# A change to a kernel

A Trainium2 kernel in Tile for eight cores. Each change is traced through the code before it is run; then its result is given, and at the end why.

## The inputs

From the reference program:

~~~python
kernel_name = 'mk_adaln_d1_jaxref_r4_11f3d8'
~~~

The reference program's inputs, by name, type and shape, before any split over the cores:

~~~text
L0_attn_hidden_states: bfloat16 [4, 1024, 512]
L0_attn_q_w: bfloat16 [512, 512]
L0_attn_q_b: bfloat16 [512]
L0_attn_k_w: bfloat16 [32, 512]
L0_attn_k_b: bfloat16 [32]
L0_attn_v_w: bfloat16 [32, 512]
L0_attn_v_b: bfloat16 [32]
L0_attn_o_w: bfloat16 [512, 512]
L0_attn_o_b: bfloat16 [512]
L0_ffn_SU_ug: bfloat16 [512]
L0_ffn_SU_dp: bfloat16 [2048]
L0_ffn_Wscale_ug: bfloat16 [4096]
L0_ffn_Wscale_dp: bfloat16 [512]
L0_ffn_W_up: bfloat16 [2048, 512]
L0_ffn_W_gate: bfloat16 [2048, 512]
L0_ffn_W_down: bfloat16 [512, 2048]
L0_c: bfloat16 [4, 512]
L0_wmod: bfloat16 [512, 3072]
~~~

## The kernel

This version passes the check below.

~~~python
import math
from contextlib import ExitStack
import ml_dtypes
import numpy as np
import concourse.bass as bass
from concourse import mybir
BF = mybir.dt.bfloat16
F32 = mybir.dt.float32
AF = mybir.ActivationFunctionType
OP = mybir.AluOpType
AX = mybir.AxisListType
def input_shard_spec():
    ab = ("core_a", "core_b")
    abh = ("core_a", "core_b", "hbm")
    return {
        "L0_attn_hidden_states": (ab, None, None),
        "L0_wmod": (None, abh),
        "L0_ffn_W_up": (abh, None),
        "L0_ffn_W_gate": (abh, None),
        "L0_ffn_W_down": (abh, None),
    }
def _had(n):
    h = np.array([[1.0]])
    while h.shape[0] < n:
        h = np.block([[h, h], [h, -h]])
    return h
def _consts():
    ident = np.eye(128)
    h128 = _had(128)
    a4 = np.zeros((128, 128))
    h4 = _had(4)
    for i in range(32):
        for c in range(4):
            for c2 in range(4):
                a4[i * 4 + c, c2 * 32 + i] = h4[c, c2]
    a16 = np.zeros((128, 128))
    h16 = _had(16)
    for d in range(8):
        for c in range(16):
            for c2 in range(16):
                a16[d * 16 + c, c2 * 8 + d] = h16[c, c2]
    k = np.arange(128)
    tri = (k[:, None] <= k[None, :]).astype(np.float64)
    return np.concatenate([ident, h128, a4, a16, tri], axis=1).astype(ml_dtypes.bfloat16)
def _flags():
    f = np.zeros((2, 128, 4))
    for p in range(2):
        for s in range(4):
            f[p, :, s] = 1.0 if (s % 2 == 1) == (p == 0) else 0.0
    return f.astype(ml_dtypes.bfloat16)
OWN = ([0, 3, 4, 7], [1, 2, 5, 6])
def kernel(tc, ins, outs):
    nc = tc.nc
    x_in = ins["L0_attn_hidden_states"]
    out = outs[0]
    pid = nc.partition_id()
    par = pid % 2
    cst_d = nc.inline_tensor(_consts(), name="cst_tab")
    flg_d = nc.inline_tensor(_flags(), name="flg_tab")
    with (
        ExitStack() as stack,
        tc.sbuf_pool(name="w", bufs=1) as P,
        tc.sbuf_pool(name="work", bufs=2) as W,
        tc.psum_pool(name="pS", bufs=2) as PS,
        tc.psum_pool(name="pA", bufs=1) as PA,
        tc.psum_pool(name="pM", bufs=3) as PM,
    ):
        def mm(name, dtype=F32, shape=None):
            return PM.tile(shape or [128, 512], dtype, name=name, tag="mm")
        cst = P.tile([128, 640], BF, name="cst")
        ident = cst[:, 0:128]
        h128 = cst[:, 128:256]
        a4 = cst[:, 256:384]
        a16 = cst[:, 384:512]
        tri = cst[:, 512:640]
        crow = P.tile([4, 512], BF, name="crow")
        wm = P.tile([128, 4, 384], BF, name="wm")
        xo = P.tile([128, 4, 512], BF, name="xo")
        xt = P.tile([128, 4, 512], BF, name="xt")
        kvw = P.tile([64, 512], BF, name="kvw")
        qw = P.tile([128, 4, 512], BF, name="qw", tag="t4")
        NR = 65
        rows = P.tile([NR, 128], BF, name="rows")
        vbr = P.tile([1, 32], BF, name="vbr")
        flg = P.tile([128, 4], BF, name="flg")
        raw = P.tile([128, 3, 8, 128], BF, name="raw", tag="t6")
        ow = P.tile([128, 4, 512], BF, name="ow")
        modx = P.tile([128, 8, 8], F32, name="modx")
        wug = [P.tile([128, 8, 2, 4, 128], BF, name=f"wug{h}") for h in range(2)]
        wdn = P.tile([128, 8, 16, 64], BF, name="wdn")
        gat = [P.tile([128, 8, 512], BF, name=f"gat{s}") for s in range(4)]
        cc = stack.enter_context(tc.collective(
            replica_groups=[list(range(8))],
            shared_outs=[modx[:], wug[0][:], wug[1][:], wdn[:]] + [g[:] for g in gat], sems=8))
        stack.enter_context(tc.manual_schedule(engines={
            mybir.EngineType.PE, mybir.EngineType.Activation, mybir.EngineType.DVE,
            mybir.EngineType.Pool, mybir.EngineType.SP}))
        ones = P.tile([128, 128], BF, name="ones")
        nc.vector.memset(ones[:], 1.0)
        warm = P.tile([128, 8], F32, name="warm")
        nc.scalar.activation(warm[:], ones[:, 0:8], AF.Tanh)
        mine_mod = P.tile([128, 8, 8], F32, name="mine_mod")
        nc.vector.memset(mine_mod[:], 0.0)
        vx = P.tile([128, 8, 33], BF, name="vx")
        vm = P.tile([128, 4, 33], BF, name="vm")
        nc.vector.memset(vx[:, :, 32:33], 1.0)
        mhalf = P.tile([128, 4], F32, name="mhalf")
        nc.vector.memset(mhalf[:], -0.5)
        own_t = [par, 3 - par, par + 4, 7 - par]
        oth_t = [1 - par, par + 2, 5 - par, par + 6]
        nc.sync.dma_start(out=crow[:], in_=ins["L0_c"][:, :])
        nc.sync.dma_start(out=cst[:], in_=cst_d[:, :])
        nc.sync.dma_start(out=wm[:], in_=ins["L0_wmod"].rearrange("(k p) n -> p k n", p=128))
        for s in range(4):
            nc.sync.dma_start(out=xo[:, s, :], in_=x_in[0, bass.ds(own_t[s] * 128, 128), :])
        nc.sync.dma_start(out=kvw[0:32, :], in_=ins["L0_attn_k_w"][:, :])
        nc.sync.dma_start(out=kvw[32:64, :], in_=ins["L0_attn_v_w"][:, :])
        nc.sync.dma_start(out=qw[:], in_=ins["L0_attn_q_w"].rearrange("(k p) n -> p k n", p=128))
        def raw_src(n):
            return ins[n][:, :].flatten().rearrange("(g q p) -> q g p", q=128, p=128)
        r0 = 0
        for n, k in (("L0_attn_q_b", 4), ("L0_ffn_SU_ug", 4), ("L0_ffn_SU_dp", 16), ("L0_attn_o_b", 4),
                     ("L0_ffn_Wscale_dp", 4), ("L0_ffn_Wscale_ug", 32)):
            q = nc.sync if k == 32 or n == "L0_ffn_SU_dp" else nc.gpsimd
            q.dma_start(out=rows[r0:r0 + k, :], in_=ins[n].rearrange("(c p) -> c p", p=128))
            r0 += k
        kb_row = ins["L0_attn_k_b"].rearrange("(o n) -> o n", o=1)
        nc.gpsimd.dma_start(out=rows[64:65, :].rearrange("o (g n) -> o g n", g=4),
                            in_=kb_row.unsqueeze(1).to_broadcast([1, 4, 32]))
        nc.sync.dma_start(out=vbr[:], in_=ins["L0_attn_v_b"].rearrange("(o n) -> o n", o=1))
        for s in range(4):
            nc.sync.dma_start(out=xt[:, s, :], in_=x_in[0, bass.ds(oth_t[s] * 128, 128), :])
        for h in range(2):
            for i, n in enumerate(("L0_ffn_W_up", "L0_ffn_W_gate")):
                nc.sync.dma_start(out=raw[:, i, 4 * h:4 * h + 4, :], in_=raw_src(n)[:, 4 * h:4 * h + 4, :])
        nc.sync.dma_start(out=raw[:, 2, :, :], in_=raw_src("L0_ffn_W_down"))
        nc.sync.dma_start(out=ow[:], in_=ins["L0_attn_o_w"].rearrange("(k p) n -> p k n", p=128))
        nc.sync.dma_start(out=flg[:], in_=flg_d[bass.ds(par, 1), :, :].rearrange("o p f -> p (o f)"))
        pcT = mm("pcT", BF, [128, 4, 4])
        for k in range(4):
            nc.tensor.transpose(pcT[:, k, :], crow[:, 128 * k:128 * k + 128], ident[0:4, 0:4])
        cth = P.tile([128, 4, 4], F32, name="cth")
        nc.scalar.activation(cth[:], pcT[:], AF.Tanh, scale=0.5)
        csT = P.tile([128, 4, 4, 2], BF, name="csT")
        nc.vector.scalar_tensor_tensor(csT[:], cth[:].unsqueeze(3).to_broadcast([128, 4, 4, 2]), 1.0,
                                       pcT[:].unsqueeze(3).to_broadcast([128, 4, 4, 2]), OP.add, OP.mult)
        pmod = mm("pmod", shape=[128, 3, 8])
        for j in range(3):
            for k in range(4):
                nc.tensor.matmul(pmod[:, j, :], wm[:, k, 128 * j:128 * j + 128], csT[:, k, :, :],
                                 start=(k == 0), stop=(k == 3))
        modc = P.tile([128, 24], F32, name="modc")
        SA, CA, GA, SB, CB, GB = (4 * v for v in range(6))
        class LN:
            def __init__(self, n):
                self.n = n
                self.mv = W.tile([128, 4, 2], F32, name="mv", bufs=3)
                self.rs = W.tile([128, 4], F32, name="rs", bufs=3)
                self.nm = W.tile([128, 4], F32, name="nm", bufs=3)
            def stat(self, i, src):
                st = W.tile([128, 6], F32, name="st", bufs=4)
                nc.vector.bn_stats(st[:], src)
                nc.vector.bn_aggr(self.mv[:, i, :], st[:])
            def root(self, a, b):
                ve = W.tile([128, 4], F32, name="ve", bufs=3)
                nc.vector.tensor_scalar(ve[:, a:b], self.mv[:, a:b, 1], 1e-5, 0.0, OP.add, OP.add)
                nc.gpsimd.tensor_tensor(out=self.rs[:, a:b], in0=ve[:, a:b], in1=mhalf[:, a:b], op=OP.pow)
            def neg(self, a, b):
                nc.vector.scalar_tensor_tensor(self.nm[:, a:b], self.mv[:, a:b, 0], -1.0, self.rs[:, a:b],
                                               OP.mult, OP.mult)
            def act(self, i, dst, src):
                nc.scalar.activation(dst, src, AF.Identity, bias=self.nm[:, i:i + 1], scale=self.rs[:, i:i + 1])
            def dve(self, i, dst, src):
                nc.vector.tensor_scalar(dst, src, self.mv[:, i, 0:1], self.rs[:, i:i + 1], OP.subtract, OP.mult)
        xn = P.tile([128, 8, 512], BF, name="xn", tag="t8a")
        hT = P.tile([128, 4, 1024], BF, name="hT", tag="t8b")
        lo, lt = LN(4), LN(4)
        lo.stat(0, xo[:, 0, :])
        nc.vector.tensor_scalar(mine_mod[:, :, 0:3], pmod[:].rearrange("p j s -> p s j"), 0.5, 0.0, OP.mult, OP.add)
        inc = cc.remote_dma_broadcast_einops(modx[:], mine_mod[:], remote_sem=cc.sems[0],
                                             rearrange="R p S f -> S p R f")
        cc.wait_inc(cc.sems[0], inc, acquire=[modx[:]])
        lo.stat(1, xo[:, 1, :])
        lo.root(0, 2)
        lo.stat(2, xo[:, 2, :])
        lo.stat(3, xo[:, 3, :])
        lo.root(2, 4)
        lo.dve(0, xn[:, 0, :], xo[:, 0, :])
        lo.dve(1, xn[:, 1, :], xo[:, 1, :])
        lo.dve(2, xn[:, 2, :], xo[:, 2, :])
        lo.dve(3, xn[:, 3, :], xo[:, 3, :])
        def heat(n):
            dum = mm("dum")
            for _ in range(n):
                nc.tensor.matmul(dum[:], ones[:], cst[:, 0:512], start=True, stop=True)
        qwT = P.tile([128, 4, 512], BF, name="qwT")
        kwT = P.tile([128, 4, 4, 32], BF, name="kwT")
        vwT = P.tile([128, 4, 32], BF, name="vwT")
        def qw_t(k):
            pt = mm("ptq", BF, [128, 1024])
            for o in range(4):
                nc.tensor.transpose(pt[:, 128 * o:128 * o + 128], qw[:, o, 128 * k:128 * k + 128], ident)
            nc.scalar.copy(qwT[:, k, :], pt[:, 0:512])
        heat(5)
        pk = mm("pk", BF, [128, 1024])
        for k in range(4):
            nc.tensor.transpose(pk[:, 64 * k:64 * k + 64], kvw[:, 128 * k:128 * k + 128], ident[0:64, 0:64])
        pkv = pk[:, 0:256].rearrange("p (k t f) -> p k t f", k=4, t=2)
        nc.scalar.copy(vwT[:], pkv[:, :, 1, :])
        nc.scalar.copy(kwT[:], pkv[:, :, 0, :].unsqueeze(2).to_broadcast([128, 4, 4, 32]))
        heat(3)
        for k in range(4):
            qw_t(k)
        prow = mm("prow", BF, [128, 1024])
        nc.tensor.transpose(prow[:, 0:NR], rows[:], ident[0:NR, 0:NR])
        cols = P.tile([128, NR], F32, name="cols")
        pvb = PA.tile([128, 32], F32, name="pvb", tag="pa")
        nc.tensor.matmul(pvb[:], ones[0:1, :], vbr[:], start=True, stop=True)
        vbb = P.tile([128, 32], F32, name="vbb")
        lt.stat(0, xt[:, 0, :])
        nc.vector.tensor_copy(out=cols[:], in_=prow[:, 0:NR])
        QB, SUG, SDP, OB, WSD, WSU, WSG, KB = 0, 4, 8, 24, 28, 32, 48, 64
        nc.vector.tensor_copy(out=vbb[:], in_=pvb[:])
        mine_dn = P.tile([128, 16, 64], BF, name="mine_dn")
        mine_ug = [P.tile([128, 2, 4, 128], BF, name=f"mine_ug{h}") for h in range(2)]
        def prep_ug(h):
            for i in range(2):
                p1 = mm("p1", shape=[128, 4, 128])
                for g in range(4):
                    nc.tensor.matmul(p1[:, g, :], raw[:, i, 4 * h + g, :], a4, start=True, stop=True)
                s1 = W.tile([128, 4, 4, 32], BF, name="s1")
                s1v, p1v = s1[:].rearrange("p c g i -> p g c i"), p1[:].rearrange("p g (c i) -> p g c i", c=4)
                if h == 0:
                    nc.scalar.copy(s1v, p1v)
                else:
                    nc.vector.tensor_copy(out=s1v, in_=p1v)
                yield
                p2 = mm("p2", shape=[128, 4, 128])
                nc.tensor.matmul(p2[:], h128, s1[:], start=True, stop=True)
                nc.vector.tensor_tensor(out=mine_ug[h][:, i, :, :], in0=p2[:],
                                        in1=sus[:, 0:4].unsqueeze(2).to_broadcast([128, 4, 128]), op=OP.mult)
                yield
            inc = cc.remote_dma_broadcast_einops(
                wug[h][:].rearrange("p r a c n -> p r (a c n)"), mine_ug[h][:].rearrange("p a c n -> p (a c n)"),
                remote_sem=cc.sems[1 + h], repeat="R p f -> S p R f")
            cc.wait_inc(cc.sems[1 + h], inc, acquire=[wug[h][:]])
            yield
        def prep_dn():
            for g4 in range(2):
                p1 = mm("p1", shape=[128, 4, 128])
                for g in range(4):
                    nc.tensor.matmul(p1[:, g, :], raw[:, 2, 4 * g4 + g, :], a16, start=True, stop=True)
                s1d = W.tile([128, 4, 128], BF, name="s1d")
                nc.vector.tensor_copy(out=s1d[:], in_=p1[:])
                yield
                p3 = mm("p3", shape=[128, 4, 16, 8])
                nc.tensor.matmul(p3[:], h128, s1d[:], start=True, stop=True)
                nc.vector.tensor_tensor(
                    out=mine_dn[:].rearrange("p c (g d) -> p g c d", d=8)[:, 4 * g4:4 * g4 + 4, :, :],
                    in0=p3[:],
                    in1=sus[:, 4:20].unsqueeze(1).unsqueeze(3).to_broadcast([128, 4, 16, 8]), op=OP.mult)
                yield
            inc = cc.remote_dma_broadcast_einops(
                wdn[:].rearrange("p r c n -> p r (c n)"), mine_dn[:].rearrange("p c n -> p (c n)"),
                remote_sem=cc.sems[3], repeat="R p f -> S p R f")
            cc.wait_inc(cc.sems[3], inc, acquire=[wdn[:]])
            yield
        qT = P.tile([128, 4, 512], BF, name="qT")
        kT = P.tile([128, 1024], BF, name="kT")
        def xn_t(half):
            pts = [PS.tile([128, 2, 512], BF, name="pth", tag="ps") for _ in range(2)]
            for s in range(4):
                for c in range(4):
                    nc.tensor.transpose(pts[c // 2][:, c % 2, 128 * s:128 * s + 128],
                                        xn[:, 4 * half + s, 128 * c:128 * c + 128], ident)
            return pts
        def h_evac(half, pts, act):
            for ch in range(4):
                dst, src = hT[:, ch, 512 * half:512 * half + 512], pts[ch // 2][:, ch % 2, :]
                if (ch < 2) == act:
                    if act:
                        nc.scalar.activation(dst, src, AF.Identity, bias=modc[:, SA + ch:SA + ch + 1],
                                             scale=modc[:, CA + ch:CA + ch + 1])
                    else:
                        nc.vector.tensor_scalar(dst, src, modc[:, CA + ch:CA + ch + 1],
                                                modc[:, SA + ch:SA + ch + 1], OP.mult, OP.add)
        def k_proj(half):
            pkk = PA.tile([128, 512], F32, name="pkk", tag="pa")
            for k in range(4):
                nc.tensor.matmul(pkk[:], kwT[:, k, :, :], hT[:, k, 512 * half:512 * half + 512],
                                 start=(k == 0), stop=(k == 3))
            yield
            nc.vector.tensor_scalar(kT[:, 512 * half:512 * half + 512], pkk[:], cols[:, KB:KB + 1], 0.0, OP.add, OP.add)
            yield
        def v_proj(half):
            pv = PA.tile([128, 4, 32], F32, name="pv", tag="pa")
            for s in range(4):
                for k in range(4):
                    t0 = 512 * half + 128 * s
                    nc.tensor.matmul(pv[:, s, :], hT[:, k, t0:t0 + 128], vwT[:, k, :], start=(k == 0), stop=(k == 3))
            nc.vector.tensor_tensor(out=vx[:, 4 * half:4 * half + 4, 0:32], in0=pv[:],
                                    in1=vbb[:].unsqueeze(1).to_broadcast([128, 4, 32]), op=OP.add)
        def q_proj(f):
            pq = mm("pq")
            for k in range(4):
                nc.tensor.matmul(pq[:], qwT[:, k, 128 * f:128 * f + 128], hT[:, k, 0:512],
                                 start=(k == 0), stop=(k == 3))
            nc.scalar.activation(qT[:, f, :], pq[:], AF.Identity, bias=cols[:, f:f + 1], scale=1.0)
        gates = P.tile([128, 2, 4], F32, name="gates")
        sgh = P.tile([128, 16], F32, name="sgh")
        wprod = P.tile([128, 16], F32, name="wprod")
        brow = P.tile([128, 2, 4], F32, name="brow")
        pt0 = xn_t(0)
        nc.vector.tensor_copy(out=modc[:].rearrange("p (r j) -> p r j", j=3), in_=modx[:, :, 0:3])
        for v in (CA, CB):
            nc.vector.tensor_scalar(modc[:, v:v + 4], modc[:, v:v + 4], 1.0, 0.0, OP.add, OP.add)
        h_evac(0, pt0, True)
        lt.stat(1, xt[:, 1, :])
        h_evac(0, pt0, False)
        sus = P.tile([128, 20], F32, name="sus")
        nc.vector.tensor_scalar(sus[:, 0:4], cols[:, SUG:SUG + 4], 1.0 / math.sqrt(512.0), 0.0, OP.mult, OP.add)
        nc.vector.tensor_scalar(sus[:, 4:20], cols[:, SDP:SDP + 16], 1.0 / math.sqrt(2048.0), 0.0, OP.mult, OP.add)
        G = nc.gpsimd
        for e, v in enumerate((GA, GB)):
            sg = W.tile([128, 4], F32, name="sg4")
            G.tensor_scalar(sg[:], modc[:, v:v + 4], 0.0, 0.0, OP.is_ge, OP.add)
            mg = W.tile([128, 4], F32, name="mg4")
            G.tensor_scalar(mg[:], modc[:, v:v + 4], 0.25, 0.0, OP.max, OP.add)
            ml = W.tile([128, 4], F32, name="ml4")
            G.tensor_scalar(ml[:], modc[:, v:v + 4], -0.25, 0.0, OP.min, OP.add)
            G.tensor_tensor(out=mg[:], in0=mg[:], in1=ml[:], op=OP.subtract)
            G.tensor_tensor(out=mg[:], in0=mg[:], in1=sg[:], op=OP.mult)
            G.tensor_tensor(out=gates[:, e, :], in0=mg[:], in1=ml[:], op=OP.add)
        G.tensor_tensor(out=brow[:, 0, :], in0=gates[:, 0, :], in1=cols[:, OB:OB + 4], op=OP.mult)
        G.tensor_tensor(out=brow[:, 1, :], in0=gates[:, 1, :], in1=cols[:, WSD:WSD + 4], op=OP.mult)
        gob = P.tile([128, 512], BF, name="gob")
        gb = P.tile([128, 512], F32, name="gb")
        woT = P.tile([128, 4, 512], BF, name="woT", tag="t4")
        xr = P.tile([128, 4, 512], BF, name="xr")
        def row_bcast(e, dst):
            dgs = []
            for o in range(4):
                dg = W.tile([128, 128], BF, name="dg", bufs=4)
                nc.gpsimd.tensor_scalar(dg[:], ident, brow[:, e, o:o + 1], 0.0, OP.mult, OP.add)
                dgs.append(dg)
            yield
            pb = mm("pb")
            for o in range(4):
                nc.tensor.matmul(pb[:, 128 * o:128 * o + 128], ones[:], dgs[o][:], start=True, stop=True)
            nc.vector.tensor_copy(out=dst[:], in_=pb[:])
            yield
        def xr_steps():
            for s in range(4):
                nc.gpsimd.tensor_tensor(out=xr[:, s, :], in0=xo[:, s, :], in1=gob[:], op=OP.add)
                yield
        def wo_steps():
            for o in range(4):
                nc.gpsimd.tensor_scalar(ow[:, o, :], ow[:, o, :], gates[:, 0, o:o + 1], 0.0, OP.mult, OP.add)
            yield
            for k in range(4):
                pt = mm("pto", BF, [128, 1024])
                for o in range(4):
                    nc.tensor.transpose(pt[:, 128 * o:128 * o + 128], ow[:, o, 128 * k:128 * k + 128], ident)
                nc.vector.tensor_copy(out=woT[:, k, :], in_=pt[:, 0:512])
                if k % 2:
                    yield
        ug1, pdn, wo, ro, rb, xrs = prep_ug(1), prep_dn(), wo_steps(), row_bcast(0, gob), row_bcast(1, gb), xr_steps()
        next(ro)
        ug0 = prep_ug(0)
        next(ug0)
        kp = k_proj(0)
        next(kp)
        lt.stat(2, xt[:, 2, :])
        q_proj(0)
        next(kp)
        lt.stat(3, xt[:, 3, :])
        lt.root(0, 4)
        next(ug0)
        q_proj(1)
        next(ug0)
        next(ro)
        lt.neg(0, 4)
        lt.dve(0, xn[:, 4, :], xt[:, 0, :])
        lt.dve(1, xn[:, 5, :], xt[:, 1, :])
        lt.act(2, xn[:, 6, :], xt[:, 2, :])
        lt.dve(3, xn[:, 7, :], xt[:, 3, :])
        next(wo)
        q_proj(2)
        next(ug0)
        q_proj(3)
        v_proj(0)
        pt1 = xn_t(1)
        h_evac(1, pt1, True)
        h_evac(1, pt1, False)
        next(ug0)
        kp = k_proj(1)
        next(kp)
        next(kp)
        v_proj(1)
        nc.gpsimd.tensor_tensor(out=vm[:], in0=vx[:, 4:8, :],
                                in1=flg[:].unsqueeze(2).to_broadcast([128, 4, 33]), op=OP.mult)
        nc.vector.tensor_scalar(sgh[:], cols[:, WSG:WSG + 16], 0.5, 0.0, OP.mult, OP.add)
        nc.vector.tensor_tensor(out=wprod[:], in0=sgh[:], in1=cols[:, WSU:WSU + 16], op=OP.mult)
        scale = 1.0 / math.sqrt(32.0)
        t8a = P.tile([128, 2, 4, 512], BF, name="t8a", tag="t8a")
        attn = t8a[:, 0, :, :]
        xn2 = t8a[:, 1, :, :]
        x1 = P.tile([128, 4, 512], BF, name="x1", tag="t8b")
        units = []
        for s in range(4):
            for gp in range(2):
                blocks = [("o", s), ("t", s)] + [(w, j) for j in range(s) for w in ("o", "t")]
                for b, (kind, j) in enumerate(blocks):
                    units.append((s, gp, kind, j, b == 0, b == len(blocks) - 1))
        ps_of, pt_of, pa_of = {}, {}, {}
        def qk(i):
            s, gp, kind, j, first, last = units[i]
            ps = PS.tile([128, 2, 4, 128], F32, name="ps", tag="ps")
            kc = 128 * j + (512 if kind == "t" else 0)
            for u in range(2):
                r = 32 * (2 * gp + u)
                nc.tensor.matmul(ps[:, u, :, :], kT[r:r + 32, kc:kc + 128], qT[r:r + 32, :, 128 * s:128 * s + 128],
                                 start=True, stop=True)
            ps_of[i] = ps
        def ex(i):
            s, gp, kind, j, first, last = units[i]
            pT = W.tile([128, 8, 128], BF, name="pT", bufs=5)
            nc.scalar.activation(pT[:], ps_of.pop(i)[:].rearrange("p u f q -> p (u f) q"), AF.Exp, scale=scale)
            if kind == "o" and j == s:
                nc.gpsimd.affine_select(out=pT[:], in_=pT[:], pattern=[[0, 8], [1, 128]], compare_op=OP.is_ge,
                                        fill=0.0, base=0, channel_multiplier=-1)
            pt_of[i] = pT
        def av(i):
            s, gp, kind, j, first, last = units[i]
            if first:
                pa_of[0] = PA.tile([128, 8, 33], F32, name="pa", tag="pa")
            pa, pT = pa_of[0], pt_of.pop(i)
            v = vx[:, j, :] if kind == "o" else (vm[:, j, :] if j == s else vx[:, 4 + j, :])
            for e in range(8):
                nc.tensor.matmul(pa[:, e, :], pT[:, e, :], v, start=(first and e == 0), stop=(last and e == 7),
                                 skip_group_check=True)
            if last:
                rc = W.tile([128, 8, 1], F32, name="rc")
                nc.vector.reciprocal(rc[:], pa[:, :, 32:33])
                for u in range(2):
                    nc.vector.tensor_tensor(
                        out=attn[:, s, :].rearrange("p (f g d) -> p g f d", g=4, d=32)[:, 2 * gp + u],
                        in0=pa[:, 4 * u:4 * u + 4, 0:32],
                        in1=rc[:, 4 * u:4 * u + 4, :].to_broadcast([128, 4, 32]), op=OP.mult)
        h2Ta = P.tile([128, 2, 4, 256], BF, name="h2Ta", tag="t6")
        def o_steps(s):
            pt = mm("pta", BF, [128, 1024])
            for k in range(4):
                nc.tensor.transpose(pt[:, 128 * k:128 * k + 128], attn[:, s, 128 * k:128 * k + 128], ident)
            aT = W.tile([128, 4, 128], BF, name="aT")
            nc.vector.tensor_copy(out=aT[:].rearrange("p k q -> p (k q)"), in_=pt[:, 0:512])
            yield
            po = mm("po")
            for k in range(4):
                nc.tensor.matmul(po[:], aT[:, k, :], woT[:, k, :], start=(k == 0), stop=(k == 3))
            nc.vector.tensor_tensor(out=x1[:, s, :], in0=po[:], in1=xr[:, s, :], op=OP.add)
            l = LN(1)
            l.stat(0, x1[:, s, :])
            l.root(0, 1)
            yield
            l.dve(0, xn2[:, s, :], x1[:, s, :])
            yield
            pt = mm("pt2", BF, [128, 4, 128])
            for k in range(4):
                nc.tensor.transpose(pt[:, k, :], xn2[:, s, 128 * k:128 * k + 128], ident)
            for k in range(4):
                nc.vector.tensor_scalar(h2Ta[:, s // 2, k, 128 * (s % 2):128 * (s % 2) + 128], pt[:, k, :],
                                        modc[:, CB + k:CB + k + 1], modc[:, SB + k:SB + k + 1], OP.mult, OP.add)
            yield
        gTa = P.tile([128, 2, 16, 256], BF, name="gTa", tag="t16")
        def up_steps(half):
            for mi in range(16):
                r, hf = mi % 8, mi // 8
                m = 2 * r + hf
                pf = mm("pf", shape=[128, 2, 256])
                for a in (1, 0):
                    for k in range(4):
                        nc.tensor.matmul(pf[:, a, :], wug[hf][:, r, a, k, :], h2Ta[:, half, k, :],
                                         start=(k == 0), stop=(k == 3))
                    if a == 1:
                        yield
                th = W.tile([128, 256], F32, name="th", bufs=3)
                nc.scalar.activation(th[:], pf[:, 1, :], AF.Tanh, scale=sgh[:, m:m + 1])
                z = W.tile([128, 256], BF, name="z", bufs=3)
                nc.vector.scalar_tensor_tensor(z[:], th[:], 1.0, pf[:, 1, :], OP.add, OP.mult)
                nc.vector.scalar_tensor_tensor(gTa[:, half, m, :], pf[:, 0, :], wprod[:, m:m + 1], z[:],
                                               OP.mult, OP.mult)
                yield
        def down(s):
            pd = mm("pd")
            for c in range(16):
                nc.tensor.matmul(pd[:], gTa[:, s // 2, c, 128 * (s % 2):128 * (s % 2) + 128], wdn[:, :, c, :],
                                 start=(c == 0), stop=(c == 15))
            y = W.tile([128, 512], F32, name="y", bufs=1)
            nc.vector.tensor_tensor(out=y[:], in0=pd[:], in1=gb[:], op=OP.mult)
            fin = W.tile([128, 512], BF, name="fin", bufs=2)
            nc.vector.tensor_tensor(out=fin[:], in0=y[:], in1=x1[:, s, :], op=OP.add)
            inc = cc.remote_dma_broadcast_einops(gat[s][:], fin[:], remote_sem=cc.sems[4 + s],
                                                 repeat="R p f -> S p R f")
            cc.wait_inc(cc.sems[4 + s], inc, acquire=[gat[s][:]])
            for p in range(2):
                t = OWN[p][s]
                nc.sync.dma_start(
                    out=out[:, 128 * t:128 * t + 128, :].rearrange("b p d -> p b d"),
                    in_=gat[s][:].rearrange("q (b t) d -> q t b d", t=2)[:, p, :, :])
        osteps = [o_steps(s) for s in range(4)]
        ups = up_steps(0)
        plan = {
            0: [ug1], 1: [ug1], 2: [ug1, xrs], 3: [wo, ug1], 4: [wo, ug1], 5: [xrs],
            6: [osteps[0]], 7: [osteps[0], xrs], 8: [pdn], 9: [osteps[0], pdn, xrs], 10: [osteps[0]], 11: [pdn],
            12: [pdn, pdn],
            14: [osteps[1], rb], 15: [rb, osteps[1]], 17: [osteps[1]], 18: [osteps[1]],
            26: [osteps[2]], 27: [osteps[2]], 29: [osteps[2]], 30: [osteps[2]],
        }
        acc = 0.0
        n = len(units)
        LAG = 2
        qk(0)
        for i in range(n + LAG):
            if i + 1 < n:
                qk(i + 1)
            if i < n:
                ex(i)
            for g in plan.get(i, []):
                next(g, None)
            if i >= 19:
                acc += 1.25
                while acc >= 1:
                    next(ups, None)
                    acc -= 1
            if i >= LAG:
                av(i - LAG)
        next(osteps[3])
        next(ups, None)
        next(ups, None)
        next(osteps[3])
        for _ in ups:
            pass
        next(osteps[3])
        down(0)
        next(osteps[3])
        down(1)
        for _ in up_steps(1):
            pass
        down(2)
        down(3)
~~~

## The check

Each version is built for the chip and then run in the instruction-level simulator with its race detector on. The run must end, and the outputs must be finite and agree with the reference within bounds. A version can fail by a data race, a semaphore race, a deadlock, NaN or inf, wrong values, a read of memory that it has not written, or a refusal by the build. The simulator fills memory that was never written with NaN and refuses most reads of bytes that still belong to an earlier tile. Tile gives a tile its slot at its first write; tiles of one tag take their slots in the order in which the code first writes them, while other ready work may be reordered; a deadlock over slots is found when the kernel is built.

## Change 1, to the kernel above

~~~diff
--- before.py
+++ after.py
@@ -315,7 +315,6 @@
         for v in (CA, CB):
             nc.vector.tensor_scalar(modc[:, v:v + 4], modc[:, v:v + 4], 1.0, 0.0, OP.add, OP.add)
         h_evac(0, pt0, True)
-        lt.stat(1, xt[:, 1, :])
         h_evac(0, pt0, False)
         sus = P.tile([128, 20], F32, name="sus")
         nc.vector.tensor_scalar(sus[:, 0:4], cols[:, SUG:SUG + 4], 1.0 / math.sqrt(512.0), 0.0, OP.mult, OP.add)
@@ -365,42 +364,41 @@
                 if k % 2:
                     yield
         ug1, pdn, wo, ro, rb, xrs = prep_ug(1), prep_dn(), wo_steps(), row_bcast(0, gob), row_bcast(1, gb), xr_steps()
-        next(ro)
         ug0 = prep_ug(0)
         next(ug0)
         kp = k_proj(0)
         next(kp)
+        lt.stat(1, xt[:, 1, :])
         lt.stat(2, xt[:, 2, :])
         q_proj(0)
         next(kp)
         lt.stat(3, xt[:, 3, :])
         lt.root(0, 4)
-        next(ug0)
         q_proj(1)
-        next(ug0)
-        next(ro)
         lt.neg(0, 4)
         lt.dve(0, xn[:, 4, :], xt[:, 0, :])
         lt.dve(1, xn[:, 5, :], xt[:, 1, :])
         lt.act(2, xn[:, 6, :], xt[:, 2, :])
         lt.dve(3, xn[:, 7, :], xt[:, 3, :])
+        next(ro)
         next(wo)
+        next(ug0)
         q_proj(2)
-        next(ug0)
-        q_proj(3)
-        v_proj(0)
         pt1 = xn_t(1)
         h_evac(1, pt1, True)
         h_evac(1, pt1, False)
         next(ug0)
+        q_proj(3)
+        v_proj(0)
         kp = k_proj(1)
         next(kp)
         next(kp)
-        v_proj(1)
-        nc.gpsimd.tensor_tensor(out=vm[:], in0=vx[:, 4:8, :],
-                                in1=flg[:].unsqueeze(2).to_broadcast([128, 4, 33]), op=OP.mult)
-        nc.vector.tensor_scalar(sgh[:], cols[:, WSG:WSG + 16], 0.5, 0.0, OP.mult, OP.add)
-        nc.vector.tensor_tensor(out=wprod[:], in0=sgh[:], in1=cols[:, WSU:WSU + 16], op=OP.mult)
+        def kv_rest():
+            v_proj(1)
+            nc.gpsimd.tensor_tensor(out=vm[:], in0=vx[:, 4:8, :],
+                                    in1=flg[:].unsqueeze(2).to_broadcast([128, 4, 33]), op=OP.mult)
+            nc.vector.tensor_scalar(sgh[:], cols[:, WSG:WSG + 16], 0.5, 0.0, OP.mult, OP.add)
+            nc.vector.tensor_tensor(out=wprod[:], in0=sgh[:], in1=cols[:, WSU:WSU + 16], op=OP.mult)
         scale = 1.0 / math.sqrt(32.0)
         t8a = P.tile([128, 2, 4, 512], BF, name="t8a", tag="t8a")
         attn = t8a[:, 0, :, :]
@@ -412,6 +410,7 @@
                 blocks = [("o", s), ("t", s)] + [(w, j) for j in range(s) for w in ("o", "t")]
                 for b, (kind, j) in enumerate(blocks):
                     units.append((s, gp, kind, j, b == 0, b == len(blocks) - 1))
+        order = [0, 2, 1, 3] + list(range(4, len(units)))
         ps_of, pt_of, pa_of = {}, {}, {}
         def qk(i):
             s, gp, kind, j, first, last = units[i]
@@ -510,26 +509,32 @@
                     in_=gat[s][:].rearrange("q (b t) d -> q t b d", t=2)[:, p, :, :])
         osteps = [o_steps(s) for s in range(4)]
         ups = up_steps(0)
+        o = osteps
         plan = {
-            0: [ug1], 1: [ug1], 2: [ug1, xrs], 3: [wo, ug1], 4: [wo, ug1], 5: [xrs],
-            6: [osteps[0]], 7: [osteps[0], xrs], 8: [pdn], 9: [osteps[0], pdn, xrs], 10: [osteps[0]], 11: [pdn],
-            12: [pdn, pdn],
-            14: [osteps[1], rb], 15: [rb, osteps[1]], 17: [osteps[1]], 18: [osteps[1]],
-            26: [osteps[2]], 27: [osteps[2]], 29: [osteps[2]], 30: [osteps[2]],
+            0: [ug0, ro], 1: [ug0], 2: [xrs], 3: [ug1], 4: [wo], 5: [ug1, xrs], 6: [wo], 7: [ug1, o[0]],
+            9: [ug1, o[0], xrs], 10: [ug1], 11: [pdn, xrs], 12: [o[0]], 13: [o[0], pdn],
+            15: [o[1], pdn], 16: [rb], 17: [o[1], pdn], 18: [rb, pdn], 19: [o[1]], 20: [o[1]],
+            27: [o[2]], 29: [o[2]], 31: [o[2]], 32: [o[2]],
         }
         acc = 0.0
         n = len(units)
         LAG = 2
-        qk(0)
+        qk(order[0])
+        qk(order[1])
+        ex(order[0])
+        kv_rest()
         for i in range(n + LAG):
-            if i + 1 < n:
-                qk(i + 1)
-            if i < n:
-                ex(i)
-            for g in plan.get(i, []):
+            if 0 < i and i + 1 < n:
+                qk(order[i + 1])
+            if 0 < i < n:
+                ex(order[i])
+            steps = plan.get(i, [])
+            for g in steps:
                 next(g, None)
-            if i >= 19:
-                acc += 1.25
+            if i < 21 and len(steps) < 2:
+                heat(1)
+            if i >= 21:
+                acc += 1.5
                 while acc >= 1:
                     next(ups, None)
                     acc -= 1
~~~

### Trace

1. The diff, in order.
 - `lt.stat(1)` moves from between the two `h_evac(0, ...)` calls to just before `lt.stat(2)` (DVE, tags `st` and `mv`).
 - The first `next(ro)` and some `next(ug0)` calls move later; `q_proj(3)` and `v_proj(0)` move behind `xn_t(1)` (tags `ps`, `mm`, `pa`).
 - `v_proj(1)`, `vm`, `sgh` and `wprod` go into `kv_rest()`.
 - `order = [0, 2, 1, 3] + ...` permutes the score units.
 - `plan` is rewritten, with `o = osteps` as a new name.
 - Two `qk` calls, one `ex` and `kv_rest()` come before the loop; `heat(1)` runs on light trips below 21; `ups` starts at 21 with 1.5 per trip.

2. Statistics. `lt.root(0, 4)` reads `mv[:, 0:4, 1]`. `stat(0)` is issued beside `cols`, and `stat(1)`, `stat(2)` and `stat(3)` all still precede `root`. All four columns are written first, so this move closes.

3. Do the generators still finish? `prep_ug` has 5 steps. `ug0` gets one early, one before `q_proj(2)`, one after `h_evac(1, ...)`, then trips 0 and 1: 5. `ug1`: trips 3, 5, 7, 9, 10: 5. `pdn`: 11, 13, 15, 17, 18: 5. `wo`: one early, then 4 and 6: 3. `ro`: one early, then trip 0: 2. `rb`: 16, 18. `xrs`: 2, 5, 9, 11. Each `o_steps` gets 4. Every broadcast and its `wait_inc` is issued once, on the same semaphores as before.

4. Does `order` disturb the accumulator? Units 0 and 1 belong to (s=0, gp=0), and 2 and 3 to gp=1. `pa_of[0]` holds one tile, so an interleaved `av` would mix the groups. The unchanged line is `av(i - LAG)`, so `av` goes 0, 1, 2, 3. At trip 2 `av(0)` uses the `pT` made before the loop; trip 3 `av(1)` uses the one from trip 2; trip 4 `av(2)` uses the one from trip 1. Five `pT` slots cover that: the sixth write, at trip 5, reuses the slot of unit 0, and the seventh, at trip 6, that of unit 1, consumed at trip 3. Finite and in the right group.

5. `ps` slots: two tiles of 4 KiB, four banks. Before the loop units 0 and 2 fill them and `ex(0)` empties one; at trip 1 `qk(1)` takes it. `kv_rest()` comes before every `av`, so `vx` and `vm` are written ahead of their readers, and `sgh` ahead of trip 21. Closed.

6. Data readiness. `attn` row s=0 ends with `av(3)` at trip 5, and `o[0]` begins at 7. Row 1 ends with `av(11)` at 13, and `o[1]` begins at 15. Row 2 ends with `av(23)` at 25, `o[2]` at 27. `gob` is written at trip 0 and read at 2; `woT` is complete at 6 and read at 9; `h2Ta` half 0 is complete at 20 and `ups` starts at 21. These hold.

7. Shared tags in pool `P`, `bufs=1`. `t4`: `qw` is last read in `qw_t`, before `woT`. `t8a`: `xn` is last read in `xn_t(1)`, before `attn`. `t8b`: `hT` is last read in `kv_rest()`, before `x1` at trip 9. `t6`: `raw` and `h2Ta`. `raw` is read by `prep_ug` and by `prep_dn` through `raw[:, 2, 4 * g4 + g, :]`; its last reader is the third `pdn` step, g4=1, now at trip 15. `h2Ta` is first written in the fourth step of `o[0]`, now at trip 13 (7, 9, 12, 13). The new tile is thus written earlier in code than the old tile's last read.

8. Is that already so in the passing kernel? There `o[0]` ran at 6, 7, 9, 10 and `pdn` had its third step at 11. DVE would stand at trip 10 on `h2Ta` until PE reached trip 11. Between them PE had `av(8)`: `first`, as units 4 to 7 are gp=0 and 8 to 11 gp=1. Its new `pa` needs the DVE reads of `av(7)`, issued at trip 9, ahead of the stalled write. The p1 matmul at trip 11 stands early in that plan step, before `av(9)`, and `mm` has three slots with only `pt2` held. So PE gets through, `raw` is released and DVE resumes. The stall was harmless there.

9. The same walk with the new numbers. Trip 13, plan `[o[0], pdn]`: PE transposes into `pt2`; DVE then meets the `tensor_scalar` into `h2Ta` and waits for `raw` to be released. The second `pdn` step follows: PE writes `p3` (its `s1d` was copied at trip 11), and the DVE multiply queues behind the stalled write. `av(11)` is `last`: PE does its matmuls, and the `reciprocal` and two multiplies that read `pa` queue on DVE behind the same write.

10. Trip 14: `qk(15)`, `ex(14)` on ScalarE, no plan, `heat(1)`. `dum` takes the third `mm` slot, with `pt2` and `p3` holding the others. Then `av(12)`: unit 12 opens s=2, so `first` is true and a new `pa` is written. Tag `pa` has one slot, and its previous tile still has the DVE reads of `av(11)` outstanding. PE stops here.

11. Can PE reach the trip 15 matmul anyway? `manual_schedule` names PE, Activation, DVE, Pool and SP, so the streams keep the code's order. The Trainium skill's PSUM page says the VectorE queue is strict FIFO and matmuls start and complete in program order. Even past `av(12)`, trip 15 lists `o[1]` before `pdn`, and its transposes read `attn` row 1, written by the stalled DVE multiplies. The cycle is: DVE `h2Ta` write waits on `raw`; `raw` waits on the PE matmul at trip 15; PE waits on `pa`; `pa` waits on DVE work behind the `h2Ta` write.

12. Remaining places: `heat(1)` writes a bank that nobody reads, and `ups` receives 31 steps in the loop with the rest drained afterwards. `o` as a kernel-level name is shadowed in the nested functions by their own loops. Nothing there fails.

13. Weighing: the slot cycle over `t6` and `pa` depends on no timing, only on each engine's order, and it comes before any output. No value fault or race was found beside it. The forecast is a deadlock, probably reported when the kernel is built; the remaining doubt is whether the scheduler may move the `pdn` matmul ahead.

Verdict before the run: it deadlocks (chance of passing: 9 in 100).

### Result

The version deadlocked.

~~~text
concourse.bass_interp.DeadlockException: Deadlock detected!
Tile h2Ta_477 (needed by I-794, InstTensorScalarPtr from kernel.py::471) is waiting for a slot of tag 't6' of pool 'w' (bufs=1); all of that tag's slots are held by raw_126.
Tile pa_820 (needed by I-821, InstMatmult from kernel.py::439) is waiting for a slot of tag 'pa' (without tag= or offset=, a tile's tag is its name) of pool 'pA' (bufs=1); all of that tag's slots are held by pa_737.
If the tiles on a line above must be live at the same time, raise bufs= for their tag or give some of them another tag.
Core 0, ins I-795, InstTensorScalarPtr from kernel.py::471 deadlocked waiting for instruction I-794, InstTensorScalarPtr from kernel.py::471 to start in instruction I-795
Core 0, ins I-796, InstTensorScalarPtr from kernel.py::471 deadlocked waiting for instruction I-794, InstTensorScalarPtr from kernel.py::471 to start in instruction I-796
Core 0, ins I-800, InstTensorTensor from kernel.py::258 deadlocked waiting for instruction I-797, InstTensorScalarPtr from kernel.py::471 to start in instruction I-800
Core 0, ins I-810, InstReciprocal from kernel.py::443 deadlocked waiting for instruction I-800, InstTensorTensor from kernel.py::258 to start in instruction I-810
Core 0, ins I-811, InstTensorTensor from kernel.py::445 deadlocked waiting for instruction I-810, InstReciprocal from kernel.py::443 to complete in instruction I-811
Core 0, ins I-812, InstTensorTensor from kernels/t
~~~

## Trying a fix

Steps 7 to 11 found this fault. `h2Ta_477`, wanted by I-794, waits for `raw_126` in tag `t6`; `pa_820`, wanted by I-821, waits for `pa_737`, whose reader I-810 queues behind I-800 and I-794. The repair must put the third `pdn` step before the fourth `o[0]` step.

~~~diff
--- before.py
+++ after.py
@@ -513,6 +513,6 @@
         plan = {
             0: [ug0, ro], 1: [ug0], 2: [xrs], 3: [ug1], 4: [wo], 5: [ug1, xrs], 6: [wo], 7: [ug1, o[0]],
-            9: [ug1, o[0], xrs], 10: [ug1], 11: [pdn, xrs], 12: [o[0]], 13: [o[0], pdn],
-            15: [o[1], pdn], 16: [rb], 17: [o[1], pdn], 18: [rb, pdn], 19: [o[1]], 20: [o[1]],
+            9: [ug1, o[0], xrs], 10: [ug1], 11: [pdn, xrs], 12: [o[0], pdn], 13: [pdn, o[0]],
+            15: [o[1], pdn], 16: [rb], 17: [o[1], pdn], 18: [rb], 19: [o[1]], 20: [o[1]],
             27: [o[2]], 29: [o[2]], 31: [o[2]], 32: [o[2]],
         }
~~~

`pdn` now steps at 11, 12, 13, 15 and 17, still five. Its last read of `raw` stands on PE before the `pt2` transposes, so the `h2Ta` write waits only for earlier work. Trip 13 needs two `mm` slots of three, and both `s1d` tiles have their own slot. One `heat(1)` leaves trip 12 and one joins trip 18. No other tag has a tile written before its predecessor's last use; a race hidden behind the deadlock is the remaining risk. Chance of passing: 90 in 100.

The patched version passed the check.

The pass confirms that the patched plan builds without the deadlock, with no race or wrong value; the patched version was not run on a chip. It cures the fault, giving up some spread: the second and third `pdn` steps fall on trips 12 and 13. The sentence that the repair "must put the third `pdn` step before the fourth `o[0]` step" is too strict: the kernel before the change has that `pdn` step at trip 11, after the fourth `o[0]` step at trip 10, and passes. The order chosen is one that is safe, not the only one. The forecast's "No other tag has a tile written before its predecessor's last use" is to be read slot by slot: two `ps` tiles are written before the loop, but each has its own slot.

## Why change 1 failed

The deciding rule comes from the check's description: a tile gets its slot at its first write. Tag `t6` has one slot, so that write must wait for the last use of the tile holding it. With every engine kept in code order, a last use that stands later in the code is safe only if nothing that it waits for, the earlier work on its own engine included, needs work queued behind the waiting write. Before the change, the `pa` tile of `av(8)` needed only DVE reads issued at trip 9, ahead of the write at trip 10.

On a chip. The build stops while the instructions are being ordered, so no program exists and nothing reaches a chip.

The trace in hindsight. The real cause was reached. Steps 7 to 11 decided it, and the message names the same two waits. The patched version reverses the order that step 7 found and passes.

Step 12 is false in "writes a bank that nobody reads": `dum` takes one of the three shared `mm` slots, whose banks later tiles use and read; only its values go unread. Step 10 counts it correctly.

The result settles step 13's doubt: the scheduler did not move the `pdn` matmul ahead. The trace named no second fault, and the run of the patched version showed none.

To carry over. When a change moves generator steps in a manual schedule, compare, for each slot that passes from one tile to another, the place in the code of the old tile's last use with that of the new tile's first write, within a trip too. If the write comes first, walk the work that the last use must wait for, its own engine's earlier work included, and look for anything that needs work behind the stalled write: a result, or a slot, here that of `pa`.
